# A change to a kernel

A Trainium2 kernel in Tile for eight cores. Each change is traced through the code before it is run; then its result is given, and at the end why.

## The inputs

From the reference program:

~~~python
kernel_name = 'mk_macaron_d1_jaxref_r8_a1b366'
~~~

The reference program's inputs, by name, type and shape, before any split over the cores:

~~~text
L0_attn_x: bfloat16 [2, 1024, 512]
L0_attn_Wq: bfloat16 [512, 512]
L0_attn_bq: bfloat16 [512]
L0_attn_Wk: bfloat16 [512, 512]
L0_attn_bk: bfloat16 [512]
L0_attn_Wv: bfloat16 [512, 512]
L0_attn_bv: bfloat16 [512]
L0_attn_Wo: bfloat16 [512, 512]
L0_attn_bo: bfloat16 [512]
L0_ffn_gate: bfloat16 [8, 16]
L0_ffn_kernel: bfloat16 [512, 512]
L0_ffn_bias: bfloat16 [512]
L0_ffn_lora_A: bfloat16 [16, 32, 512]
L0_ffn_lora_B: bfloat16 [16, 512, 32]
L0_ffn_lora_A_shared: bfloat16 [32, 512]
L0_ffn_lora_B_shared: bfloat16 [512, 32]
~~~

## The kernel

This version passes the check below. Parts that the changes do not touch are left out, as marked.

~~~python
import numpy as np
import ml_dtypes
from concourse import mybir
import concourse.bass as bass
AF = mybir.ActivationFunctionType
OP = mybir.AluOpType
BF = mybir.dt.bfloat16
F32 = mybir.dt.float32
# ... lines 9 to 15 stand in the diff
SUM_MIN = float(np.float32(np.exp(-70.0)))
ONE2 = float(np.array([0x3F803F80], np.uint32).view(np.float32)[0])
def input_shard_spec():
    return {
        "L0_attn_Wq": (AX, None),
        "L0_attn_Wk": (AX, None),
        "L0_attn_Wv": (AX, None),
        "L0_attn_Wo": (None, AX),
        "L0_ffn_lora_A": (None, None, AX),
        "L0_ffn_lora_B": (None, AX, None),
        "L0_ffn_lora_A_shared": (None, AX),
# ... lines 27 to 40 stand in the diff
    t[:, C_EV + 1] = np.where((p // 16) % 2 == 1, QSUM, -1.0)
# ... lines 42 to 55 stand in the diff
    t[:, 0:128] = (p[:, None] // 16) == (p[None, :] // 16)
    t[:, 128:136] = (p[:, None] // 16) == np.arange(8)[None, :]
    return t
def full_mask_table():
    R = np.arange(8)[None, :, None, None, None, None]
    q = np.arange(64)[:, None, None, None, None, None]
    Bk = np.arange(4)[None, None, None, :, None, None]
    r = np.arange(8)[None, None, None, None, :, None]
    j = np.arange(16)[None, None, None, None, None, :]
    m = np.where(128 * Bk + 16 * r + j > 128 * (q // 16) + 16 * R + q % 16, -1e30, 0.0)
    return np.concatenate([np.zeros_like(m), m], 2).astype(np.float32).reshape(64, 8 * 1024)
def dram_const(nc, arr, name):
    a = np.ascontiguousarray(arr.astype(ml_dtypes.bfloat16))
    h = nc.inline_tensor(a.view(np.uint8), name=name)
    return h.bitcast(BF)
def kernel(tc, ins, outs):
# ... lines 72 to 83 stand in the diff
    btab = dram_const(nc, block_table(), "btab")
    ftab = dram_const(nc, full_mask_table(), "ftab")
    PE, ACT, DVE, POOL = nc.tensor, nc.scalar, nc.vector, nc.gpsimd
    def T(shape, dt, name):
        return sb.tile(shape, dt, name=name)
    def PM(shape, dt=F32):
        return ps_m.tile(shape, dt, name="misc")
    nc.scalar.preload_act_table_set("natural_log_exp_and_others")
    pid = nc.sync.partition_id()
    ct = T([128, C_N], BF, "ct")
    x = [T([128, 512], BF, f"x{t}") for t in range(2)]
    kern = T([128, 4, 512], BF, "kern")
# ... lines 96 to 100 left out
    wraw = {n: T([64, 512], BF, f"raw{n}") for n in "kqv"}
    wo = T([128, 4, 64], BF, "wo")
    msk = T([128, 128], BF, "msk")
# ... lines 104 to 110 stand in the diff
    def load_x(t):
        for b in range(2):
            nc.sync.dma_start(
                out=x[t][64 * b:64 * b + 64, :],
                in_=X[b].rearrange("(B r) d -> B r d", B=8)[4 * t:4 * t + 4, bass.ds(pid * 16, 16), :])
# ... lines 116 to 133 stand in the diff
    shift = T([128, 1], F32, "shift")
    DVE.memset(shift[:], -SHIFT)
    ones = T([128, 128], BF, "ones")
# ... lines 137 to 149 stand in the diff
    DVE.memset(V32[0][:].bitcast(F32)[:, :, :, 8:16], ONE2)
    for t in range(2):
# ... lines 152 to 154 left out
    WT = {n: T([128, 4, 8, 64], BF, f"WT{n}") for n in "kqv"}
    Wo_all = T([64, 8, 512], BF, "Wo_all")
    Wo_p = T([128, 4, 512], BF, "Wo_p")
# ... lines 158 to 161 left out
    with tc.collective(
            replica_groups=G8, sems=37,
            shared_outs=[A_all[:], B_all[:], Wo_all[:], u_all[:]] + [WT[n][:] for n in "kqv"]
# ... lines 165 to 167 left out
        def bcast(dst, src, pat, **sizes):
            s = next(semi)
# ... lines 170 to 193 stand in the diff
                PE.matmul(gp[:, 8 * k:8 * k + 8], lhsT=ct[0:16, C_E + 128 * k:C_E + 128 * (k + 1)], rhs=gt[:], start=True, stop=True)
            gps = T([128, 4, 2, 2, 2], BF, "gps")
            DVE.tensor_copy(gps[:].rearrange("p k t b j -> p k b t j"), gp[:].rearrange("p (k b t j) -> p k b t j", k=4, b=2, t=2))
            gflat = gps[:].rearrange("p k t b j -> p k (t b j)")
            for k, eng in ((0, DVE), (2, POOL)):
                eng.tensor_tensor(gsel[:, k:k + 2], gflat[:, k:k + 2].unsqueeze(3).broadcast_to([128, 2, 8, 32]),
                                  ct[:, C_DE:C_DE + 32].unsqueeze(1).unsqueeze(1).broadcast_to([128, 2, 8, 32]), OP.mult)
        def a_prep():
            apz = PP([64, 288])
            for k in range(4):
                PE.matmul(apz[:, 0:256], lhsT=la[:, k, :], rhs=gsel[:, k].rearrange("p g r -> p (g r)"), start=(k == 0), stop=(k == 3))
            PE.matmul(apz[:, 256:288], lhsT=asd[:], rhs=ident[0:32, 0:32], start=True, stop=True, skip_group_check=True)
            ACT.copy(asrc[:], apz[:])
            bcast(A_all[:], asrc[:], "R (p s) f -> S (R p) s f", s=4, p=16)
        def b_prep1():
            lbp = PP([128, 4, 64], BF)
# ... lines 210 to 215 stand in the diff
        def b_prep2():
            bp = PP([128, 2, 64])
            for t in range(2):
                for k in range(4):
                    PE.matmul(bp[:, t, :], lhsT=gsel[:, k, 4 * t:4 * t + 4, :].rearrange("p g r -> p (g r)"), rhs=lbt[:, k, :], start=(k == 0), stop=(k == 3))
            ACT.copy(bsrc[:, 0:2, :], bp[:])
            bcast(B_all[:], bsrc[:], "R p c o -> S p R c o")
        def wprep(n):
            wp = PP([128, 4, 64], BF)
            wv = wraw[n][:].rearrange("d (p s) -> d s p", s=4)
            for s in range(4):
                PE.transpose(wp[:, s, :], wv[:, s], ident[0:64, 0:64])
            ws = T([128, 4, 64], BF, f"wsrc{n}")
# ... lines 229 to 235 stand in the diff
            ws = T([64, 512], BF, "wosrc")
            DVE.tensor_copy(ws[:], wp[:].rearrange("p t o -> p (t o)"))
            bcast(Wo_all[:], ws[:], "R p o -> S p R o")
# ... lines 239 to 245 stand in the diff
            h = T([128, 4, 128], BF, f"h{key}")
            hT = T([128, 4, 128], BF, f"hT{key}")
            R = slice(lo, hi)
            yield "L"
# ... lines 250 to 257 stand in the diff
            yield "L"
# ... lines 259 to 268 stand in the diff
            for s in range(4):
                PE.transpose(hp[s // 2][:, s % 2, lo:hi] if fast else hp[0][:, s, lo:hi], h[R, s, :], ident[R, lo:hi])
            yield "L"
            if fast:
                DVE.tensor_copy(hT[:, 0:2, R], hp[0][:, :, R])
                ACT.copy(hT[:, 2:4, R], hp[1][:, :, R])
            elif cp is ACT:
                ACT.copy(hT[:, :, R], hp[0][:, :, R])
# ... lines 277 to 290 stand in the diff
            up = PM([128, 2, 128])
            um = sb.tile([128, 128], BF, name=f"um{t}")
            for s in range(4):
                PE.matmul(up[:, 0, R], lhsT=A_all[:, s, 128 * t:128 * t + 128], rhs=hT[:, s, R], start=(s == 0), stop=(s == 3))
            for s in range(4):
                PE.matmul(up[:, 1, R], lhsT=A_all[:, s, 160:288], rhs=hT[:, s, R], start=(s == 0), stop=(s == 3), skip_group_check=True)
            yield "L"
            DVE.tensor_tensor(um[:, R], up[:, 0, R], mu[:, R], OP.mult)
            if True:
                DVE.tensor_copy(ust[t][96:128, R], up[96:128, 1, R])
            yield "H"
            for c in range(0, 512, n):
                PE.matmul(fp[R, c:c + n], lhsT=um[:, R], rhs=B_all[:, c // 64:(c + n) // 64, t, :], start=False, stop=False, skip_group_check=True)
                PE.matmul(fp[R, c:c + n], lhsT=ust[t][:, R], rhs=B_all[:, c // 64:(c + n) // 64, 2, :], start=False, stop=True, skip_group_check=True)
            res["fp"] = fp
        x1 = [T([128, 512], F32, f"x1{t}") for t in range(2)]
        x1r = [T([128, 512], F32, f"x1r{t}") for t in range(2)]
        x2 = [T([128, 512], F32, f"x2{t}") for t in range(2)]
# ... lines 309 to 327 stand in the diff
                PE.matmul(kp[:], lhsT=WT["k"][:, s, 2 * hg:2 * hg + 2, :].rearrange("p r d -> p (r d)"), rhs=h2T[:, s, :], start=False, stop=(s == 3))
# ... lines 329 to 448 stand in the diff
                    nlow[0] += 1
                    DVE.reciprocal(rc[:].rearrange("p b u a o -> p (b u a o)"), fl[:])
                    for i in range(B):
# ... lines 452 to 460 stand in the diff
                op[tau, lo] = PM([128, 512])
            PE.matmul(op[tau, lo][lo:hi, :], lhsT=attnT[tau][:, hg, lo:hi], rhs=Wo_p[:, hg, :], start=(hg == 0), stop=(hg == 3))
        def store(tau, b):
            nc.sync.dma_start(out=out[b].rearrange("(B p) d -> p B d", B=8)[:, 4 * tau:4 * tau + 4, :],
                              in_=Y_all[tau][:, 4 * b:4 * b + 4, :])
        def tail(tau, lo, hi):
            res = {}
            R = slice(lo, hi)
            for k in range(2):
                yield "H"
                for hg in range(2 * k, 2 * k + 2):
                    wo_mm(tau, hg, lo, hi)
            yield "L"
            DVE.tensor_tensor(x2[tau][R, :], op[tau, lo][R, :], x1r[tau][R, :], OP.add)
            yield from ln_T(x2[tau][:], f"c{tau}{lo}", lo, hi, res, rstd="pool")
            yield from ffn(res["hT"], tau, lo, hi, res)
            yield "L"
            DVE.scalar_tensor_tensor(yt[tau][R, :], res["fp"][R, :], 0.5, x2[tau][R, :], OP.mult, OP.add)
            c0, c1 = lo // 16, hi // 16
            bcast(Y_all[tau][:, c0:c1, :], yt[tau][R, :], "R (c i) f -> S (R i) c f", c=c1 - c0, i=16)
            for b in range(2):
                if lo <= 64 * b < hi:
                    store(tau, b)
        def last_tail(lo, hi):
            R = slice(lo, hi)
            res = {}
# ... lines 487 to 493 left out
            b = lo // 64
            for c in (0, 256):
                DVE.scalar_tensor_tensor(yt[1][R, c:c + 256], res["fp"][R, c:c + 256], 0.5, x2[1][R, c:c + 256], OP.mult, OP.add)
                bcast(Y_all[1][:, 4 * b:4 * b + 4, c:c + 256], yt[1][R, c:c + 256], "R (c i) f -> S (R i) c f", c=4, i=16)
                nc.sync.dma_start(out=out[b].rearrange("(B p) d -> p B d", B=8)[:, 4:8, c:c + 256],
                                  in_=Y_all[1][:, 4 * b:4 * b + 4, c:c + 256])
        xs = [T([128, 512], BF, "x1hi"), T([128, 512], BF, "x1lo")]
        def split_x1(lo, hi):
            R = slice(lo, hi)
            POOL.tensor_copy(xs[0][R, :], x1r[1][R, :])
# ... lines 504 to 514 stand in the diff
        fsum = T([1, 1], F32, "fsum")
        fall = T([1, 1], F32, "fall")
        def unsafe_qk():
            qm = PM([128, 64])
            for t in range(2):
                for hg in range(4):
                    PE.matmul(qm[:, 32 * t + 8 * hg:32 * t + 8 * hg + 8], lhsT=Qa[t][:, hg], rhs=blk[:, 128:136], start=True, stop=True)
            j1 = T([128, 64], F32, "j1")
            DVE.tensor_scalar(j1[:], qm[:], 0.0, 0.0, OP.add, OP.max, accum_out=qmx[:])
            for t in range(2):
                DVE.tensor_reduce(kmx[:, t:t + 1], Kt[t][:].rearrange("p g i c -> p (g i c)"), mybir.AxisListType.X, OP.max, apply_absolute_value=True)
            DVE.tensor_scalar(viol[:, 0:1], qmx[:], 0.999 * QSUM, None, OP.is_gt)
            DVE.tensor_scalar(viol[:, 1:3], kmx[:], KCLIP, None, OP.is_ge)
        def unsafe_all():
            lmn = T([128, 1], F32, "lmn")
            j3 = T([128, 12], F32, "j3")
            DVE.tensor_scalar(j3[:], low[:], 0.0, 1e30, OP.add, OP.min, accum_out=lmn[:])
            DVE.tensor_scalar(viol[:, 3:4], lmn[:], SUM_MIN, None, OP.is_le)
            f = PM([1, 4])
            PE.matmul(f[:], lhsT=ones[:, 0:1], rhs=viol[:], start=True, stop=True)
            DVE.tensor_reduce(fsum[:], f[:], mybir.AxisListType.X, OP.add)
            bcast(u_all[:], fsum[:], "R p f -> S p (R f)")
        def exact_attention():
            for t, res in ((0, r0), (1, r1)):
                for hg in range(4):
                    k_proj(res["hT"], t, hg, clip=3e38)
# ... lines 541 to 548 stand in the diff
            ot = T([64, 512], BF, "ot")
            mx = T([64, 1], F32, "mx")
# ... lines 551 to 557 stand in the diff
                        S = PP([64, 2, 512])
                        kts = range(1 - tau, 2)
                        for k in kts:
                            for kap in range(4):
                                PE.matmul(S[:, k, 128 * kap:128 * kap + 128], lhsT=Qz[tau][r:r + 32, hg, e, 64 * b:64 * b + 64],
                                          rhs=K_all[tau - 1 + k][r:r + 32, hg].rearrange("p r t -> p (r t)")[:, 4 * b + kap::8],
                                          start=True, stop=True, skip_group_check=True)
                        ks = slice(1 - tau, 2)
                        DVE.tensor_tensor(sm[:, ks], S[:, ks], fm[:, ks], OP.add)
                        DVE.tensor_reduce(mx[:], sm[:, ks], mybir.AxisListType.XY, OP.max)
# ... lines 568 to 580 left out
                        c = 128 * hg + 32 * (H % 4) + 16 * (H % 8 // 4)
                        DVE.tensor_scalar(ot[:, c:c + 16], o[:], sums[:], None, OP.mult)
                    tp = PM([128, 4, 64], BF)
                    for hg in range(4):
                        PE.transpose(tp[:, hg, :], ot[:, 128 * hg:128 * hg + 128], ident[0:64, 0:64])
                    DVE.tensor_copy(attnT[tau][:, :, 64 * b:64 * b + 64], tp[:])
        class Fill:
            def __init__(self, gen):
                self.gen = gen
# ... lines 590 to 625 stand in the diff
        r0, r1 = {}, {}
        def adv(f, k=1):
            for _ in range(k):
                f.step()
        f0, f1 = Fill(front(0, r0)), Fill(front(1, r1))
        warm(6)
        gate_prep()
        adv(f0)
# ... lines 634 to 709 stand in the diff
        with tc.If(unsafe > 0, preferred_fallthrough_block=False):
            exact_attention()
            for t in range(2):
                for _ in tail(t, 0, 128):
                    pass
~~~

## The check

Each version is built for the chip and then run in the instruction-level simulator with its race detector on. The run must end, and the outputs must be finite and agree with the reference within bounds. A version can fail by a data race, a semaphore race, a deadlock, NaN or inf, wrong values, a read of memory that it has not written, or a refusal by the build. The simulator fills memory that was never written with NaN and refuses most reads of bytes that still belong to an earlier tile. Tile gives a tile its slot at its first write; tiles of one tag take their slots in the order in which the code first writes them, while other ready work may be reordered; a deadlock over slots is found when the kernel is built.

## Change 1, to the kernel above

~~~diff
--- before.py
+++ after.py
@@ -9,7 +9,6 @@
 AX = ("core_a", "core_b", "hbm")
 G8 = [list(range(8))]
 EPS = 1e-5
-NW = 1
 SHIFT = 40.0
 KCLIP = 7.0
 QSUM = 16.25
@@ -27,14 +26,14 @@
         "L0_ffn_lora_B_shared": (AX, None),
         "L0_ffn_bias": (AX,),
     }
-C_ID, C_ONE, C_MU, C_DE, C_EV, C_E = 0, 128, 256, 384, 416, 418
+C_ID, C_ID2, C_MU, C_DE, C_EV, C_E = 0, 128, 256, 384, 416, 418
 C_DL = C_E + 512
-C_N = C_DL + 128
+C_N = C_DL + 64
 def const_table():
     p = np.arange(128)
     t = np.zeros((128, C_N), np.float32)
     t[:, C_ID:C_ID + 128] = np.eye(128)
-    t[0, C_ONE:C_ONE + 128] = 1.0
+    t[:, C_ID2:C_ID2 + 128] = 2 * np.eye(128)
     t[:, C_MU:C_MU + 128] = (p[:, None] // 32) == (p[None, :] // 32)
     t[:, C_DE:C_DE + 32] = (p[:, None] % 32) == np.arange(32)[None, :]
     t[:, C_EV] = np.where((p // 16) % 2 == 0, QSUM, -1.0)
@@ -42,14 +41,15 @@
     for k in range(4):
         for n in range(16):
             t[n, C_E + 128 * k:C_E + 128 * (k + 1)] = n == 4 * k + p // 32
-    t[:, C_DL:C_DL + 128] = (p[:, None] % 32) == (p[None, :] % 16)
+    t[:, C_DL:C_DL + 64] = (p[:, None] % 32) == (np.arange(64)[None, :] % 16)
     return t
 def mask_table():
     row = np.arange(128)[:, None, None] % 32
     r = np.arange(8)[None, :, None]
     k = np.arange(128)[None, None, :]
     return np.where((row < 16) & (k > 16 * r + row), -30000.0, 0.0).astype(np.float32).reshape(128, 1024)
-SLOTS = {0: (3, 2), 1: (2, 2), 2: (0, 8), 3: (1, 1)}
+KAPS = ((0, 3), (1, 2))
+SLOTS = {0: (1, 1), 3: (0, 1), 1: (0, 2), 2: (1, 2)}
 def block_table():
     p = np.arange(128)
     t = np.zeros((128, 136), np.float32)
@@ -72,12 +72,11 @@
     nc = tc.nc
     with tc.sbuf_pool(name="sb", bufs=1) as sb, \
             tc.psum_pool(name="ps_s", bufs=2) as ps_s, \
-            tc.psum_pool(name="ps_v", bufs=1) as ps_v, \
-            tc.psum_pool(name="ps_o", bufs=1) as ps_o, \
+            tc.psum_pool(name="ps_v", bufs=2) as ps_v, \
             tc.psum_pool(name="ps_m", bufs=2) as ps_m, \
             tc.manual_schedule():
-        emit(tc, nc, ins, outs[0], sb, ps_s, ps_v, ps_o, ps_m)
-def emit(tc, nc, ins, out, sb, ps_s, ps_v, ps_o, ps_m):
+        emit(tc, nc, ins, outs[0], sb, ps_s, ps_v, ps_m)
+def emit(tc, nc, ins, out, sb, ps_s, ps_v, ps_m):
     X = ins["L0_attn_x"]
     ctab = dram_const(nc, const_table(), "ctab")
     mtab = dram_const(nc, mask_table(), "mtab")
@@ -104,7 +103,7 @@
     blk = T([128, 136], BF, "blk")
     bkz = T([128, 512], BF, "bkz")
     bqk = T([128, 4], BF, "bqk")
-    bv_r = T([128, 512], BF, "bv_r")
+    bvz = T([128, 512], BF, "bvz")
     bo_r = T([128, 512], BF, "bo_r")
     bsrc = T([128, 3, 64], BF, "bsrc")
     V32 = [T([128, 8, 32, 32], BF, f"V32{t}") for t in range(2)]
@@ -116,18 +115,23 @@
     nc.scalar.dma_start(out=gt[:], in_=ins["L0_ffn_gate"][:, :].rearrange("g n -> n g"))
     nc.scalar.dma_start(out=ct[:], in_=ctab[:, :])
     nc.scalar.dma_start(out=la[:], in_=ins["L0_ffn_lora_A"][:, :, :].rearrange("(k n) r i -> (n r) k i", k=4))
-    nc.scalar.dma_start(out=kern[:], in_=ins["L0_ffn_kernel"][:, :].rearrange("(p s) o -> p s o", s=4))
+    for w in (bkz, bvz):
+        POOL.memset(w[:].bitcast(F32), 0.0)
     load_x(0)
     nc.sync.dma_start(out=asd[:], in_=ins["L0_ffn_lora_A_shared"][:, :])
     nc.sync.dma_start(out=lb[:], in_=ins["L0_ffn_lora_B"][:, :, :].rearrange("n o r -> o n r"))
+    nc.sync.dma_start(out=kern[:], in_=ins["L0_ffn_kernel"][:, :].rearrange("(p s) o -> p s o", s=4))
     nc.sync.dma_start(out=bsd[:], in_=ins["L0_ffn_lora_B_shared"][:, :])
     nc.sync.dma_start(out=wraw["k"][:], in_=ins["L0_attn_Wk"][:, :])
     load_x(1)
-    nc.sync.dma_start(out=wraw["q"][:], in_=ins["L0_attn_Wq"][:, :])
-    nc.sync.dma_start(out=wraw["v"][:], in_=ins["L0_attn_Wv"][:, :])
+    for n in "qv":
+        nc.sync.dma_start(out=wraw[n][:], in_=ins[f"L0_attn_W{n}"][:, :])
+    for w, n in ((bkz, "k"), (bvz, "v")):
+        nc.sync.dma_start(out=w[0:1, :], in_=ins[f"L0_attn_b{n}"][:].rearrange("(a d) -> a d", a=1))
+    nc.sync.dma_start(out=blk[:], in_=btab[:, :])
     nc.sync.dma_start(out=msk[:], in_=mtab[:, bass.ds(pid * 128, 128)])
-    nc.sync.dma_start(out=blk[:], in_=btab[:, :])
     nc.sync.dma_start(out=wo[:], in_=ins["L0_attn_Wo"][:, :].rearrange("(t p) d -> p t d", p=128))
+    nc.sync.dma_start(out=bo_r[:], in_=ins["L0_attn_bo"][:].rearrange("(a d) -> a d", a=1).broadcast_to([128, 512]))
     ident = ct[:, C_ID:C_ID + 128]
     mhalf = T([128, 1], F32, "mhalf")
     DVE.memset(mhalf[:], -0.5)
@@ -137,13 +141,11 @@
     DVE.memset(ones[:].bitcast(F32), ONE2)
     epsT = T([128, 1], F32, "epsT")
     DVE.memset(epsT[:], EPS)
+    lnh = T([128, 1], F32, "lnh")
+    DVE.memset(lnh[:], float(np.log(0.5)))
     DVE.memset(bsrc[:], 0.0)
     POOL.dma_start(out=bsrc[0:1, 2, :], in_=ins["L0_ffn_bias"][:].rearrange("(a d) -> a d", a=1))
     POOL.dma_start(out=bqk[:], in_=ins["L0_attn_bq"][:].rearrange("(h p) -> p h", p=128))
-    POOL.memset(bkz[:], 0.0)
-    POOL.dma_start(out=bkz[0:1, :], in_=ins["L0_attn_bk"][:].rearrange("(a d) -> a d", a=1))
-    POOL.dma_start(out=bv_r[:], in_=ins["L0_attn_bv"][:].rearrange("(a d) -> a d", a=1).broadcast_to([128, 512]))
-    POOL.dma_start(out=bo_r[:], in_=ins["L0_attn_bo"][:].rearrange("(a d) -> a d", a=1).broadcast_to([128, 512]))
     ust = [T([128, 128], BF, f"ust{t}") for t in range(2)]
     wrm = T([128, 512], BF, "wrm")
     DVE.memset(wrm[:], 0.0)
@@ -170,24 +172,28 @@
             n = cc.remote_dma_broadcast_einops(dst, src, remote_sem=s, repeat=pat, **(dict(sizes=sizes) if sizes else {}))
             cc.wait_inc(s, n, acquire=[dst])
         bqf = T([128, 4], F32, "bqf")
+        bq4 = T([128, 4], F32, "bq4")
         thr = T([128, 2], F32, "thr")
+        par = T([128, 2], BF, "par")
+        parf = T([128, 2], F32, "parf")
         mu = ct[:, C_MU:C_MU + 128]
         gsel = T([128, 4, 8, 32], BF, "gsel")
         lbt = T([128, 4, 64], BF, "lbt")
         asrc = T([64, 288], BF, "asrc")
         def smalls():
             POOL.tensor_copy(bqf[:], bqk[:])
+            POOL.tensor_scalar(bq4[:], bqf[:], 0.25, None, OP.mult)
             POOL.tensor_copy(thr[:], ct[:, C_EV:C_EV + 2])
-        pvb = ps_v.tile([128, 8, 64], F32, name="pvb")
-        dmy = []
+            POOL.tensor_scalar(par[:], ct[:, C_EV:C_EV + 2], 0.0, None, OP.is_gt)
+            POOL.tensor_scalar(parf[:], ct[:, C_EV:C_EV + 2], 0.0, None, OP.is_gt)
         def warm(n, cols=512):
-            w = pvb[:].rearrange("p s q -> p (s q)")
+            w = PO([128, 512])
             for _ in range(n):
                 PE.matmul(w[:, 0:cols], lhsT=wrm[:, 0:128], rhs=wrm[:, 0:cols], start=True, stop=True, skip_group_check=True)
         def PP(shape, dt=F32):
             return ps_s.tile(shape, dt, name="S")
         def PO(shape, dt=F32):
-            return ps_o.tile(shape, dt, name="op")
+            return ps_v.tile(shape, dt, name="pv")
         def gate_prep():
             gp = PP([128, 32])
             for k in range(4):
@@ -210,6 +216,7 @@
             for k in range(4):
                 PE.transpose(lbp[:, k, :], lb[:, 4 * k:4 * k + 4, :].rearrange("o n r -> o (n r)"), ident[0:64, 0:64])
             ACT.copy(lbt[:], lbp[:])
+        def b_prep1s():
             bsp = PP([128, 64], BF)
             PE.transpose(bsp[96:128, :], bsd[:], ident[0:64, 0:64])
             ACT.copy(bsrc[96:128, 2, :], bsp[96:128, :])
@@ -229,7 +236,6 @@
             ACT.copy(ws[:], wp[:])
             bcast(WT[n][:], ws[:], "R p s d -> S p s R d")
         def woprep():
-            yield "H"
             wp = PM([64, 4, 128], BF)
             for t in range(4):
                 PE.transpose(wp[:, t, :], wo[:, t, :], ident)
@@ -239,7 +245,7 @@
             for h in range(4):
                 for u in range(2):
                     nc.sync.dma_start(out=Wo_p[32 * h + 16 * u:32 * h + 16 * u + 16, :, :], in_=Wo_all[16 * h:16 * h + 16, u::2, :])
-        def ln_T(xin, key, lo, hi, res, PM=PM, cp=DVE, rstd="act", fast=False):
+        def ln_T(xin, key, lo, hi, res, PM=PM, cp=DVE, rstd="act", fast=False, twice=False):
             st = T([128, 6], F32, f"st{key}")
             mv = T([128, 2], F32, f"mv{key}")
             rs = T([128, 1], F32, f"rs{key}")
@@ -250,8 +256,8 @@
             DVE.bn_stats(st[R, :], xin[R, :])
             DVE.bn_aggr(mv[R, :], st[R, :])
             if rstd == "act":
-                ACT.activation(rs[R, :], mv[R, 1:2], AF.Ln, bias=epsT[R, :])
-                ACT.activation(rs[R, :], rs[R, :], AF.Exp, scale=-0.5)
+                ACT.activation(rs[R, :], mv[R, 1:2], AF.Ln, bias=epsT[R, :], scale=0.25 if twice else 1.0)
+                ACT.activation(rs[R, :], rs[R, :], AF.Exp, scale=-0.5, bias=lnh[R, :] if twice else 0.0)
             else:
                 DVE.tensor_scalar(rs[R, :], mv[R, 1:2], EPS, None, OP.add)
                 POOL.tensor_tensor(rs[R, :], rs[R, :], mhalf[R, :], OP.pow)
@@ -259,10 +265,8 @@
             xv = xin[R, :].rearrange("t (p s) -> t s p", s=4)
             hp = [PM([128, 2, 128], BF), PM([128, 2, 128], BF)] if fast else [PM([128, 4, 128], BF)]
             if fast:
-                nm = T([128, 1], F32, f"nm{key}")
-                DVE.tensor_scalar(nm[R, :], mv[R, 0:1], rs[R, :], -1.0, OP.mult, OP.mult)
-                DVE.tensor_scalar(h[R, 0:2, :], xv[:, 0:2], mv[R, 0:1], rs[R, :], OP.subtract, OP.mult)
-                ACT.activation(h[R, 2:4, :], xv[:, 2:4], AF.Identity, bias=nm[R, :], scale=rs[R, :])
+                for k in range(2):
+                    DVE.tensor_scalar(h[R, 2 * k:2 * k + 2, :], xv[:, 2 * k:2 * k + 2], mv[R, 0:1], rs[R, :], OP.subtract, OP.mult)
             else:
                 DVE.tensor_scalar(h[R, :, :], xv, mv[R, 0:1], rs[R, :], OP.subtract, OP.mult)
             yield "H"
@@ -277,14 +281,16 @@
             else:
                 DVE.tensor_copy(hT[:, :, R], hp[0][:, :, R])
             res["hT"] = hT
-        def ffn(hT, t, lo, hi, res, act=False, PF=PM, PM=PM, halves=1):
+        def ffn(hT, t, lo, hi, res, act=False, PF=PM, PM=PM, halves=1, resid=None):
             R = slice(lo, hi)
             yield "H"
             fp = PF([128, 512])
             n = 512 // halves
+            if resid is not None:
+                PE.matmul(fp[R, :], lhsT=ct[R, C_ID2 + lo:C_ID2 + hi], rhs=resid, start=True, stop=False, skip_group_check=True)
             for s in range(4):
                 for c in range(0, 512, n):
-                    PE.matmul(fp[R, c:c + n], lhsT=hT[:, s, R], rhs=kern[:, s, c:c + n], start=(s == 0 and c == 0), stop=False, skip_group_check=True)
+                    PE.matmul(fp[R, c:c + n], lhsT=hT[:, s, R], rhs=kern[:, s, c:c + n], start=(s == 0 and c == 0 and resid is None), stop=False, skip_group_check=True)
                 if s == 1:
                     yield "H"
             yield "H"
@@ -309,19 +315,23 @@
         yt = [T([128, 512], BF, f"y{t}") for t in range(2)]
         Qz = [T([128, 4, 2, 128], BF, f"Qz{t}") for t in range(2)]
         Qr = [T([128, 4, 128], BF, f"Qr{t}") for t in range(2)]
+        Qm = [T([128, 4, 128], BF, f"Qm{t}") for t in range(2)]
         Qa = [T([128, 4, 128], BF, f"Qa{t}") for t in range(2)]
         Kt = [T([128, 4, 16, 8], BF, f"Kt{t}") for t in range(2)]
         Vt = [T([128, 512], BF, f"Vt{t}") for t in range(2)]
         attnT = [T([128, 4, 128], BF, f"attnT{t}") for t in range(2)]
-        Pm = [T([128, 2, 512], BF, f"Pm{i}") for i in range(4)]
+        Pm = [T([128, 4, 256], BF, f"Pm{i}") for i in range(4)]
         def front(t, res):
             pools = dict(PM=PP) if t else {}
             yield from ln_T(x[t][:], f"a{t}", 0, 128, res, cp=ACT if t else DVE, **pools)
-            yield from ffn(res["hT"], t, 0, 128, res, act=True, PF=PO if t else PM, **pools)
-            yield "L"
-            DVE.scalar_tensor_tensor(x1[t][:], res["fp"][:], 0.5, x[t][:], OP.mult, OP.add)
-            yield from ln_T(x1[t][:], f"b{t}", 0, 128, res, fast=(t == 0), cp=ACT)
-        def k_proj(h2T, t, hg, clip=KCLIP):
+            yield from ffn(res["hT"], t, 0, 128, res, act=True, PF=PO if t else PM, resid=x[t][:], **pools)
+            if t:
+                yield "L"
+                ACT.mul(x1[t][:], res["fp"][:], 0.5)
+                yield from ln_T(x1[t][:], f"b{t}", 0, 128, res, rstd="pool")
+            else:
+                yield from ln_T(res["fp"][:], f"b{t}", 0, 128, res, fast=True, twice=True)
+        def k_proj(h2T, t, hg, clip=KCLIP, PM=PM):
             kp = PM([128, 128])
             PE.matmul(kp[:], lhsT=bkz[:, 128 * hg:128 * hg + 128], rhs=ones[:], start=True, stop=False)
             for s in range(4):
@@ -329,120 +339,122 @@
             DVE.tensor_scalar(Kt[t][:, hg].rearrange("p i c -> p c i"), kp[:].rearrange("p (c i) -> p c i", c=8), clip, -clip, OP.min, OP.max)
             if clip == KCLIP:
                 bcast(K_all[t][:, hg], Kt[t][:, hg].rearrange("p i c -> p (i c)"), "R p t -> S p R t")
-        def q_proj(h2T, t, hg):
+        def q_proj(h2T, t, hg, PM=PM, act=False):
             qp = PM([128, 128])
             for s in range(4):
                 PE.matmul(qp[:], lhsT=WT["q"][:, s, 2 * hg:2 * hg + 2, :].rearrange("p r d -> p (r d)"), rhs=h2T[:, s, :], start=(s == 0), stop=(s == 3))
-            DVE.tensor_scalar(Qr[t][:, hg], qp[:], bqf[:, hg:hg + 1], 0.25, OP.add, OP.mult)
+            if act:
+                ACT.activation(Qr[t][:, hg], qp[:], AF.Identity, bias=bq4[:, hg:hg + 1], scale=0.25)
+            else:
+                DVE.tensor_scalar(Qr[t][:, hg], qp[:], bqf[:, hg:hg + 1], 0.25, OP.add, OP.mult)
             DVE.tensor_scalar(Qa[t][:, hg].bitcast(mybir.dt.uint16), Qr[t][:, hg].bitcast(mybir.dt.uint16), 0x7FFF, None, OP.bitwise_and)
-        def q_check(t, hg):
+        def q_check(t, hg, pool=False):
             l1 = PM([128, 128])
             PE.matmul(l1[:], lhsT=blk[:, 0:128], rhs=Qa[t][:, hg], start=True, stop=True)
+            if pool:
+                DVE.scalar_tensor_tensor(Qm[t][:, hg], l1[:], QSUM, Qr[t][:, hg], OP.is_le, OP.mult)
+                POOL.tensor_tensor(Qz[t][:, hg], Qm[t][:, hg].unsqueeze(1).broadcast_to([128, 2, 128]),
+                                   par[:].unsqueeze(2).broadcast_to([128, 2, 128]), OP.mult)
+                return
             for e in range(2):
                 DVE.scalar_tensor_tensor(Qz[t][:, hg, e], l1[:], thr[:, e:e + 1], Qr[t][:, hg], OP.is_le, OP.mult)
-        def v_proj(h2T, t, lo, hi):
+        def v_proj(h2T, t, lo, hi, act=False):
             vp = PM([128, 512])
+            PE.matmul(vp[:, 0:hi - lo], lhsT=ones[:], rhs=bvz[:, lo:hi], start=True, stop=False)
             for s in range(4):
-                PE.matmul(vp[:, 0:hi - lo], lhsT=h2T[:, s, :], rhs=WT["v"][:, s].rearrange("p r d -> p (r d)")[:, lo:hi], start=(s == 0), stop=(s == 3))
-            DVE.tensor_tensor(Vt[t][:, lo:hi], vp[:, 0:hi - lo], bv_r[:, lo:hi], OP.add)
+                PE.matmul(vp[:, 0:hi - lo], lhsT=h2T[:, s, :], rhs=WT["v"][:, s].rearrange("p r d -> p (r d)")[:, lo:hi], start=False, stop=(s == 3))
+            if act:
+                ACT.copy(Vt[t][:, lo:hi], vp[:, 0:hi - lo])
+            else:
+                DVE.tensor_copy(Vt[t][:, lo:hi], vp[:, 0:hi - lo])
         def v_bcast(t, hg):
             bcast(V_all[t][:, :, 128 * hg:128 * hg + 128], Vt[t][:, 128 * hg:128 * hg + 128], "R (c i) d -> S (R i) c d", c=8, i=16)
         def v_wide(t, hg):
             POOL.tensor_copy(V32[t][:, :, 8 * hg:8 * hg + 8, 0:16], V_all[t][:, :, 128 * hg:128 * hg + 128].rearrange("p c (h d) -> p c h d", d=16))
-        def qkv0(res):
-            h2T = res["hT"]
-            for hg in range(4):
-                yield "H"
-                k_proj(h2T, 0, hg)
-                v_proj(h2T, 0, 128 * hg, 128 * hg + 128)
-                v_bcast(0, hg)
-                q_proj(h2T, 0, hg)
-                if hg:
-                    q_check(0, hg - 1)
-                    v_wide(0, hg - 1)
-            yield "L"
-            q_check(0, 3)
-            v_wide(0, 3)
-        def q1(res):
-            for hg in range(4):
-                yield "H"
-                q_proj(res["hT"], 1, hg)
-                if hg:
-                    q_check(1, hg - 1)
-            yield "L"
-            q_check(1, 3)
-        def kv1(res):
-            h2T = res["hT"]
-            for hg in range(4):
-                yield "H"
-                k_proj(h2T, 1, hg)
-                v_proj(h2T, 1, 128 * hg, 128 * hg + 128)
-                v_bcast(1, hg)
-                if hg:
-                    v_wide(1, hg - 1)
-            yield "L"
-            v_wide(1, 3)
+        def k0(hg, **kw):
+            k_proj(r0["hT"], 0, hg, **kw)
+        def q0(hg, **kw):
+            q_proj(r0["hT"], 0, hg, **kw)
+        def v0(hg, act=False):
+            v_proj(r0["hT"], 0, 128 * hg, 128 * hg + 128, act=act)
+            v_bcast(0, hg)
+        def k1(hg):
+            k_proj(r1["hT"], 1, hg)
+        def v1(hg):
+            v_proj(r1["hT"], 1, 128 * hg, 128 * hg + 128)
+            v_bcast(1, hg)
+        def q1(hg):
+            q_proj(r1["hT"], 1, hg)
         cnt = [0]
+        def kaps(kind, kk):
+            return (2 * kk, 2 * kk + 1) if kind == "main" else KAPS[kk]
+        def slots(v, kap, *e):
+            s0, st = SLOTS[kap]
+            return v.rearrange("p (s e i) -> p s e i", e=2, i=16)[(slice(None), slice(s0, s0 + st * (3 - kap) + 1, st)) + e]
         def s_mm(tau, g):
-            hg, half, b, kind = g
-            S = ps_s.tile([128, 2, 512], F32, name="S")
+            hg, b, kind, kk = g
+            S = ps_s.tile([128, 4, 256], F32, name="S")
             kt = 0 if (tau == 0 or kind == "main") else 1
             if kind == "rest":
-                for j in range(2):
-                    r = 32 * (2 * half + j)
-                    PE.matmul(S[:, j, 0:128], lhsT=msk[r:r + 32, :], rhs=ct[r:r + 32, C_DL:C_DL + 128], start=True, stop=False, skip_group_check=True)
-            for kap in range(4):
-                for j in range(2):
-                    r = 32 * (2 * half + j)
+                for j in (0, 2, 1, 3):
+                    PE.matmul(S[:, j, 0:64], lhsT=msk[32 * j:32 * j + 32, :], rhs=ct[32 * j:32 * j + 32, C_DL:C_DL + 64], start=(j % 2 == 0), stop=False, skip_group_check=True)
+            for n, kap in enumerate(kaps(kind, kk)):
+                for j in (0, 2, 1, 3):
+                    r = 32 * j
                     lhsT = K_all[kt][r:r + 32, hg].rearrange("p r t -> p (r t)")[:, 4 * b + kap::8]
                     if kind == "main":
-                        PE.matmul(S[:, j, 128 * kap:128 * kap + 128], lhsT=lhsT, rhs=Qz[tau][r:r + 32, hg, :, 64 * b:64 * b + 64], start=True, stop=True, skip_group_check=True)
+                        PE.matmul(S[:, j, 128 * n:128 * n + 128], lhsT=lhsT, rhs=Qz[tau][r:r + 32, hg, :, 64 * b:64 * b + 64], start=True, stop=True, skip_group_check=True)
                     else:
-                        s0, st = SLOTS[kap]
-                        n = 4 - kap
-                        o = S[:, j, 0:320].rearrange("p (s e i) -> p s e i", e=2, i=16)[:, s0:s0 + st * (n - 1) + 1:st]
-                        PE.matmul(o, lhsT=lhsT, rhs=Qz[tau][r:r + 32, hg, :, 64 * b + 16 * kap:64 * b + 64].rearrange("p e (c i) -> p c e i", i=16), start=False, stop=(kap == 3), skip_group_check=True)
+                        PE.matmul(slots(S[:, j, 0:160], kap), lhsT=lhsT, rhs=Qz[tau][r:r + 32, hg, :, 64 * b + 16 * kap:64 * b + 64].rearrange("p e (c i) -> p c e i", i=16), start=False, stop=(n == 1), skip_group_check=True)
             return S
         def exp_(tau, g, S):
-            kind = g[3]
             P = Pm[cnt[0] % 4]
             cnt[0] += 1
-            n = 512 if kind == "main" else 320
+            n = 256 if g[2] == "main" else 160
             ACT.activation(P[:, :, 0:n], S[:, :, 0:n], AF.Exp, bias=shift[:])
             return P
-        pvc = [0]
+        acc = {}
+        pend = []
         nlow = [0]
         low = T([128, 12], F32, "low")
         def pv_mm(tau, g, P):
-            hg, half, b, kind = g
-            hq = 2 * hg + half
-            slot = hq if tau else pvc[0] % 8
+            hg, b, kind, kk = g
+            if tau == 0:
+                key = hg
+                slot0 = 2 * b
+            else:
+                key = 10 + 2 * b + hg // 2
+                slot0 = 2 * (hg % 2)
+            if key not in acc:
+                acc[key] = PO([128, 4, 64])
+            pvb = acc[key]
             vt = 0 if (tau == 0 or kind == "main") else 1
-            first = tau == 0 or (kind == "main" and hq == 0)
-            for kap in range(4):
-                for h in range(4):
-                    j, e = h // 2, h % 2
-                    c = 4 * b + kap
-                    lhsT = V32[vt][:, c, 4 * hq + h, :]
-                    if kind == "main":
-                        rhs = P[:, j, 128 * kap + 64 * e:128 * kap + 64 * e + 64]
-                        n = 4
-                    else:
-                        s0, st = SLOTS[kap]
-                        n = 4 - kap
-                        rhs = P[:, j, 0:320].rearrange("p (s e i) -> p s e i", e=2, i=16)[:, s0:s0 + st * (n - 1) + 1:st, e, :]
-                    o = pvb[32 * h:32 * h + 32, slot, 16 * (4 - n):64]
-                    PE.matmul(o, lhsT=lhsT, rhs=rhs, start=(first and kap == 0), stop=(kind == "rest" and kap == 3), skip_group_check=True, tile_position=(0, 32 * h))
-            if kind == "rest":
-                pvc[0] += 1
-                m = 4 if tau == 0 else 2
-                if slot % m == m - 1:
-                    k = (slot // m) % 2
-                    B = m // 2
+            opens = kk == 0 and (b == 0 if tau == 0 else kind == "main" and hg % 2 == 0)
+            for n, kap in enumerate(kaps(kind, kk)):
+                for half in range(2):
+                    for h in range(4):
+                        j, e = 2 * half + h // 2, h % 2
+                        if kind == "main":
+                            rhs = P[:, j, 128 * n + 64 * e:128 * n + 64 * e + 64]
+                            q0 = 0
+                        else:
+                            rhs = slots(P[:, j, 0:160], kap, e)
+                            q0 = 16 * kap
+                        PE.matmul(pvb[32 * h:32 * h + 32, slot0 + half, q0:64], lhsT=V32[vt][:, 4 * b + kap, 8 * hg + 4 * half + h, :], rhs=rhs,
+                                  start=(opens and n == 0 and half == 0), stop=(kind == "rest" and kk == 1 and n == 1), skip_group_check=True, tile_position=(0, 32 * h))
+            if kind == "rest" and kk == 1 and (tau or b):
+                pend.append((tau, hg, b, pvb, slot0))
+        def norms():
+            while pend:
+                tau, hg, b, pvb, slot0 = pend.pop()
+                if True:
+                    k = hg % 2
+                    B = 1 if tau else 2
+                    slots_ = slice(slot0, slot0 + 2) if tau else slice(0, 4)
                     tr = T([128, B, 2, 2, 32], F32, f"tr{tau}{k}")
                     rc = T([128, B, 2, 2, 1], F32, f"rc{tau}{k}")
                     tn = T([128, B, 2, 2, 16], BF, f"tn{tau}{k}")
-                    DVE.transpose(tr[:].rearrange("p b u a q -> p (b u a q)"), pvb[:, slot + 1 - m:slot + 1, :].rearrange("p u q -> p (u q)"))
+                    DVE.transpose(tr[:].rearrange("p b u a q -> p (b u a q)"), pvb[:, slots_, :].rearrange("p u q -> p (u q)"))
                     sums = tr[:, :, :, :, 16:17].rearrange("p b u a o -> p (b u a o)")
                     fl = T([128, 4 * B], F32, f"fl{tau}{k}")
                     DVE.tensor_scalar(fl[:], sums, SUM_MIN, 1e30, OP.max, OP.min, accum_out=low[:, nlow[0]:nlow[0] + 1])
@@ -452,9 +464,6 @@
                         DVE.tensor_tensor(tn[:, i].rearrange("p a u d -> p u a d"), tr[:, i, :, :, 0:16], rc[:, i].broadcast_to([128, 2, 2, 16]), OP.mult)
                     q0 = 64 * b if tau else 0
                     DVE.transpose(attnT[tau][:, hg, q0:q0 + 64 * B], tn[:].rearrange("p b a u d -> p (b a u d)"))
-        def stoke(n):
-            for _ in range(n):
-                PE.matmul(dmy[0][:], lhsT=wrm[:, 0:128], rhs=wrm[:], start=True, stop=True, skip_group_check=True)
         op = {}
         def wo_mm(tau, hg, lo, hi):
             if hg == 0:
@@ -504,11 +513,11 @@
             POOL.tensor_tensor(xs[1][R, :], x1r[1][R, :], xs[0][R, :], OP.subtract)
         def last_res(lo, hi):
             R = slice(lo, hi)
-            op[1, lo] = PO([128, 512])
+            op[1, lo] = PM([128, 512])
             for k in range(2):
                 PE.matmul(op[1, lo][R, :], lhsT=ident[R, R], rhs=xs[k][R, :], start=(k == 0), stop=False, skip_group_check=True)
         def last_wo(hg, lo, hi):
-            PE.matmul(op[1, lo][lo:hi, :], lhsT=attnT[1][:, hg, lo:hi], rhs=Wo_p[:, hg, :], start=False, stop=(hg == 3), skip_group_check=True)
+            PE.matmul(op[1, lo][lo:hi, :], lhsT=attnT[1][:, hg, lo:hi], rhs=Wo_p[:, hg, :], start=False, stop=(hg == HGS[-1]), skip_group_check=True)
         qmx = T([128, 1], F32, "qmx")
         kmx = T([128, 2], F32, "kmx")
         viol = T([128, 4], BF, "viol")
@@ -541,8 +550,6 @@
                 bcast(K_all[t][:], Kt[t][:].rearrange("p g i c -> p g (i c)"), "R p g t -> S p g R t")
             fm = T([64, 2, 512], BF, "fm")
             nc.sync.dma_start(out=fm[:].rearrange("p t k -> p (t k)"), in_=ftab[:, bass.ds(pid * 1024, 1024)])
-            par = T([128, 2], F32, "par")
-            DVE.tensor_scalar(par[:], thr[:], 0.0, None, OP.is_gt)
             sm = T([64, 2, 512], F32, "sm")
             pe = T([64, 2, 512], BF, "pe")
             pt = T([128, 8, 64], BF, "pt")
@@ -551,7 +558,7 @@
             sums = T([64, 1], F32, "sums")
             for tau in range(2):
                 for e in range(2):
-                    DVE.tensor_scalar(Qz[tau][:, :, e], Qr[tau][:], par[:, e:e + 1], None, OP.mult)
+                    DVE.tensor_scalar(Qz[tau][:, :, e], Qr[tau][:], parf[:, e:e + 1], None, OP.mult)
                 for b in range(2):
                     for H in range(32):
                         hg, r, e = H // 8, 32 * (H % 8 // 2), H % 2
@@ -590,36 +597,39 @@
                 self.kind = next(gen, None)
             def step(self):
                 self.kind = next(self.gen, None)
-        def attention(work, streams, hooks):
+        def attention(work, streams, plan):
             Ss, Ps = {}, {}
             n = len(work)
             live = []
-            dmy.append(PO([128, 512]))
-            def step(kinds):
+            def step():
                 while live and live[0].kind is None:
                     live.pop(0)
-                if live and live[0].kind in kinds:
+                if live:
+                    k = live[0].kind
                     live[0].step()
+                    return k
+                return None
+            def fill(t):
+                fs = plan.get(t, [])
+                for f in fs:
+                    f()
+                step()
+                norms()
             for i in range(2):
                 Ss[i] = s_mm(*work[i])
             for p in range(n // 2):
                 live += [Fill(f) for f in streams.get(p, [])]
                 i = 2 * p
-                main = work[i][1][3] == "main"
                 Ps[i] = exp_(*work[i], Ss[i])
                 if i + 2 < n:
                     Ss[i + 2] = s_mm(*work[i + 2])
-                step("HL" if main else "L")
+                pv_mm(*work[i], Ps[i])
+                fill(2 * p)
                 Ps[i + 1] = exp_(*work[i + 1], Ss[i + 1])
                 if i + 3 < n:
                     Ss[i + 3] = s_mm(*work[i + 3])
-                pv_mm(*work[i], Ps[i])
                 pv_mm(*work[i + 1], Ps[i + 1])
-                if p < 19:
-                    stoke(NW)
-                for f in hooks.get(p, []):
-                    f()
-                step("HL")
+                fill(2 * p + 1)
             for f in live:
                 while f.kind:
                     f.step()
@@ -634,76 +644,88 @@
         warm(2)
         a_prep()
         b_prep1()
+        adv(f0)
+        adv(f0)
+        b_prep1s()
+        smalls()
+        b_prep2()
+        adv(f0)
         warm(2)
-        smalls()
-        POOL.memset(V32[1][:].bitcast(F32)[:, :, :, 8:16], ONE2)
-        adv(f0)
-        warm(2)
-        adv(f0)
-        b_prep2()
-        warm(1)
-        adv(f0)
-        adv(f1)
         adv(f0, 2)
         adv(f1)
+        adv(f0)
+        adv(f0)
         wprep("k")
-        adv(f0)
         adv(f1)
         adv(f0)
+        wprep("q")
+        wprep("v")
         adv(f1)
         adv(f0)
-        wprep("q")
-        adv(f0)
+        adv(f1)
+        woprep()
         adv(f1, 2)
-        wprep("v")
-        adv(f0)
+        adv(f1)
+        adv(f0)
+        ACT.mul(x1[0][:], r0["fp"][:], 0.5)
+        adv(f0)
+        adv(f0)
+        adv(f1)
+        POOL.memset(V32[1][:].bitcast(F32)[:, :, :, 8:16], ONE2)
+        k0(0, PM=PP)
+        q0(0, PM=PP, act=True)
+        v0(0, act=True)
+        q_check(0, 0)
         adv(f1)
         adv(f1)
-        adv(f1)
-        warm(1)
-        adv(f0)
-        adv(f0)
-        adv(f0)
-        q0 = Fill(qkv0(r0))
-        adv(f1)
-        adv(q0)
-        adv(f1)
-        warm(1)
-        adv(q0)
-        adv(f1)
-        warm(1)
-        adv(f1, 2)
-        Q1 = Fill(q1(r1))
-        adv(Q1)
-        def seq(*gens):
-            for g in gens:
-                yield from g() if callable(g) else g
-        def rest(f):
-            while f.kind:
-                yield f.kind
-                f.step()
+        k0(1, PM=PP)
+        q0(1, PM=PP, act=True)
+        v0(1, act=True)
+        q_check(0, 1)
+        v_wide(0, 0)
         def residuals():
-            yield "L"
             POOL.tensor_tensor(x1r[0][:], x1[0][:], bo_r[:], OP.add)
             POOL.tensor_tensor(x1r[1][:], x1[1][:], bo_r[:], OP.add)
             split_x1(64, 128)
-            yield "L"
-            unsafe_qk()
+        HGS = (0, 2, 1, 3)
         work = []
         for hg in range(4):
             for b in range(2):
-                for half in range(2):
-                    work.append((0, (hg, half, b, "rest")))
+                for kk in range(2):
+                    work.append((0, (hg, b, "rest", kk)))
         for b in range(2):
             for kind in ("main", "rest"):
-                for hg in range(4):
-                    for half in range(2):
-                        work.append((1, (hg, half, b, kind)))
-        hooks = {19: [lambda: last_res(64, 128)]}
-        for hg in range(3):
-            hooks[21 + hg] = [lambda hg=hg: last_wo(hg, 64, 128)]
-        attention(work, {0: [seq(rest(q0), woprep, rest(Q1), lambda: kv1(r1), residuals)], 9: [tail(0, 0, 128)], 16: [tail(1, 0, 64)]}, hooks)
-        last_wo(3, 64, 128)
+                for hg in HGS:
+                    for kk in range(2):
+                        work.append((1, (hg, b, kind, kk)))
+        F = lambda f, *a, **k: (lambda: f(*a, **k))
+        plan = {
+            0: [F(v_wide, 0, 1), F(k0, 2)],
+            1: [F(q0, 2)],
+            2: [F(v0, 2), F(adv, f1)],
+            3: [F(q_check, 0, 2, True), F(k0, 3)],
+            4: [F(q0, 3)],
+            5: [F(v0, 3), F(v_wide, 0, 2)],
+            6: [F(q_check, 0, 3, True), F(adv, f1)],
+            8: [F(adv, f1, 2), F(v_wide, 0, 3)],
+            10: [F(q1, 0)],
+            12: [F(q_check, 1, 0, True), F(q1, 2)],
+            14: [F(q_check, 1, 2, True), F(q1, 1)],
+            16: [F(q_check, 1, 1, True), F(q1, 3)],
+            17: [F(k1, 0)],
+            18: [F(q_check, 1, 3, True), F(v1, 0)],
+            19: [F(k1, 2), F(v1, 2), F(v_wide, 1, 0)],
+            20: [F(k1, 1)],
+            21: [F(v1, 1), F(k1, 3), F(v_wide, 1, 2)],
+            22: [F(v1, 3)],
+            23: [F(v_wide, 1, 1)],
+            25: [F(v_wide, 1, 3), residuals],
+            27: [unsafe_qk],
+        }
+        attention(work, {12: [tail(0, 0, 128)], 16: [tail(1, 0, 64)]}, plan)
+        last_res(64, 128)
+        for hg in HGS:
+            last_wo(hg, 64, 128)
         last_tail(64, 128)
         DVE.tensor_reduce(fall[:], u_all[:], mybir.AxisListType.X, OP.max)
         unsafe = nc.values_load(fall[0:1, 0:1].bitcast(mybir.dt.int32), skip_runtime_bounds_check_because="only compared with 0")
~~~

### Trace

1. Hunks in order.
 - `NW` goes; `C_ONE` becomes `C_ID2` (2·I); the `C_DL` block shrinks to 64 columns; `SLOTS` is renumbered and `KAPS` added.
 - Pools: `ps_o` goes and `ps_v` gets 2 buffers.
 - `bv_r` becomes `bvz`; loads are reordered; `lnh`, `bq4`, `parf`, `Qm` are new, and `par` moves out of `exact_attention` and becomes BF.
 - `warm` writes `PO` tiles.
 - `ln_T` gains `twice`; `ffn` gains `resid`.
 - The k/q/v projections take pools and ACT variants.
 - `s_mm`, `exp_` and `pv_mm` use `[128, 4, 256]` scores; `norms` is split out.
 - `last_res` moves to `PM`; the startup order and the `plan` table are new.

2. PSUM space. An S tile is 4·256·4 = 4096 B, two banks; two buffers make 4. `pv` takes 2 and `misc` takes 2. The total is 8 of 8, so it fits.

3. Constants. `C_N` = 930 + 64 = 994, and both `ct` and the table use it. The slot arithmetic with `slice(s0, s0 + st * (3 - kap) + 1, st)` gives kap 0 slots 1–4, kap 3 slot 0, kap 1 slots 0, 2, 4 and kap 2 slots 1, 3. Each `kk` fills all five slots, 160 columns. The diagonal blocks are slots 0 and 1, the 64 columns that the mask matmul covers. `exp_` over 0:160 reads only written columns.

4. Bias buffers. `POOL.memset(w[:].bitcast(F32), 0.0)` writes all of `bkz` and `bvz` before `w[0:1, :]` is loaded, and Tile orders the overlap. `ones` against a single nonzero row adds the bias. `bo_r`, `par`, `parf` and `bq4` are written before their readers; their POOL operands are in SBUF.

5. Does the scaled LN give the same value? `fp` = 2x + ffn = 2·x1. With `scale=0.25` the variance becomes that of x1, and `bias=lnh` multiplies by 0.5; (fp − mean)·rs equals the old h. The resid matmul opens the bank, and the kernel matmuls have start False when `resid` is set.

6. Can `fp` of front 0 block its own `misc` slot? Yields number 1–4 in `ln_T`, 5–9 in `ffn`, 10–13 in the second `ln_T`. The advance after the f1 group reaches yield 12, where h is computed; then `ACT.mul(x1[0][:], r0["fp"][:], 0.5)` comes, and only the next advance does the transposes into the two `hp` tiles. Every reader of `fp` thus stands before `hp[1]` needs its slot. `woprep` comes earlier, while `fp` is held, but `up` has been read by then and Tile takes a slot from the free pool. No cycle.

7. Front 1 has `fp` in the `pv` tag. Before attention it reaches yield 11, past `ACT.mul(x1[1][:], ...)`. The plan advances it at 2, 6 and twice at 8, so `r1["hT"]` exists before `q1(0)` at 10.

8. Plan against use. `s_mm` runs two items ahead. Item 8 (hg 2) is issued at 6: K at 0, `q_check` at 3. Item 12 at 10: `q_check(0, 3)` at 6. Item 16 at 14: `q_check(1, 0)` at 12. Item 22 at 20: `q_check(1, 3)` at 18. Rest item 24 at 22: `k1(0)` at 17. Its PV at 24 has `v_wide(1, 0)` at 19; item 30 has `v_wide(1, 3)` at 25. `residuals` at 25 precedes the x1r read at fill 26. All closed.

9. Accumulators. For tau 0, one `pv` tile per hg opens at b 0, kk 0, half 0; each of four h starts its own quadrant, and later slots find clear bits and overwrite. For tau 1, keys 10 and 11 are alive together, two slots. Key 12 opens at item 32, after `norms` for items 29 and 31. `pend` yields 4 + 8 = 12 columns of `low`, matching its width 12.

10. Score banks. In `S[:, j, ...]`, j = 0 and 1 cover bytes 0–2047 (first bank), and j = 2 and 3 the second. The operands start at `r = 32 * j` with 32 contraction rows, so j is also the row tile: 0, 32, 64, 96. Do the bits survive? `start=(j % 2 == 0)` clears each bank once before j = 1 or 3 writes disjoint columns; main matmuls are single and clearing leaves data. Values close.

11. What orders the two row tiles inside one bank? First trip, item 0 (rest, kk 0): the mask matmuls run j = 0 (row tile 0, bank A), j = 2 (row tile 64, bank B), j = 1 (row tile 32, bank A), j = 3 (bank B). Then kap 0 repeats the sequence with 4·32 = 128 columns per matmul. In the old code j ranged over 2 and each j had 512 columns, a bank of its own, so a bank held one row tile between two exp reads.

12. The Trainium skill (TensorE) states that matmuls on different row groups run concurrently, starts about 4 ns apart; 128 warm columns take about 53 ns. With j = 0 at 0 ns, j = 2 at 4 and j = 1 at 8, j = 1 would write bank A while j = 0 still does. The alternating order puts only one matmul between them, and no 128-row matmul separates them. The skill's PSUM page says different row tiles may not access one bank at the same time, that software must synchronise them, and that measured cases raise a collision. All 128 output partitions are written, so the quadrants coincide.

13. Does Tile add the missing wait? Its documented bank tracking gives two TensorE instructions queue order only, and names exactly this case as unsafe, asking for a separate PSUM tile per row tile. No printed line adds a dependency. Main items repeat it: item 16 writes 128 columns per j, at n = 0 and 1. The last items, 46 and 47, are rest items like item 0.

14. Remaining places. `last_res` uses 64 rows, and `last_wo` then 128 rows that overlap them, so those do not run side by side. In `pv_mm` all rows are used and only column tiles differ, which the skill allows in one bank. `last_tail`'s middle lines are left out.

15. Weighing. Values, slots and plan order close. The one unclosed access is the pair j = 0 and j = 1 (likewise 2 and 3) in one bank from two row tiles, present in every score item. Whether the simulator overlaps these matmuls closely enough to report it is less certain. The forecast is a PSUM bank conflict, with a pass as the main alternative.

Verdict before the run: it fails with a data race (chance of passing: 46 in 100).

### Result

The version failed with a data race.

~~~text
concourse.bass_interp.WorkerRaceCondition: Worker process crashed during simulation: 7 (exit code 1), 8 (exit code 1)
Worker 7 raised bass_rust.PsumBankConflict: PSUM bank conflict (core 6): PE WRITE(S_493) and the earlier PE WRITE(S_493) both use PSUM bank 0, partitions 0-31, and nothing orders them: the earlier instruction is PE instruction #242 and engine PE is only synchronized with PE instructions through #228. PSUM collision: two Tensor Engine matmuls from different row tiles (stationary operands at SBUF partitions 0 and 32, tiling mode 32x128) write the same PSUM bank quadrant (partitions 0-127 and 0-127) without ordering. The PE array runs different row tiles of one tiling mode concurrently; on trn2 t [cut]
Prior Instruction I-494 :  PE Matmult out=[dt.float32@S_493_set:[[1024, 128], [1, 64]]] in=[dt.bfloat16@ct_111_set+930:[[994, 32], [1, 64]], dt.bfloat16@msk_124_set:[[128, 32], [1, 128]]] start_tensor_calc=True stop_tensor_calc=False tile_size=(32, 128) tile_position=(0, 0) ldweights=False  layer=timed_kernel
Current Instruction I-496 :  PE Matmult out=[dt.float32@S_493_set+256:[[1024, 128], [1, 64]]] in=[dt.bfloat16@ct_111_set+32738:[[994, 32], [1, 64]], dt.bfloat16@msk_124_set+4096:[[128, 32], [1, 128]]] start_tensor_calc=False stop_tensor_calc=False tile_size=(32, 128) tile_position=(32, 0) ldweights=False  layer=timed_kernel
Prior Instruction Traceback:
File "kernel.py", line 78, in kernel
emit(tc, nc, ins, outs[0], sb, ps_s, ps_v, ps_m)
File "kernel.py", line 725, in emit
attention(work, {12: [tail(0, 0, 128)], 16: [tail(1, 0, 64)]}, plan)
File "kernel.py", line 619, in attention
Ss[i] = s_mm(*work[i])
File "kernel.py", line 400, in s_mm
PE.matmul(S[:, j, 0:64], lhsT=msk[32 * j:32 * j + 32, 
~~~

## Trying a fix

Steps 10 to 13 found this fault. The message names it: PE instruction #242, `S_493` at offset 0 with `tile_position=(0, 0)`, and I-496 at `+256` with `(32, 0)`, are the mask matmuls of j = 0 and j = 1. Both write PSUM bank 0, and PE is synchronized only through #228.

~~~diff
--- before.py
+++ after.py
@@ -49,6 +49,5 @@
     k = np.arange(128)[None, None, :]
     return np.where((row < 16) & (k > 16 * r + row), -30000.0, 0.0).astype(np.float32).reshape(128, 1024)
-KAPS = ((0, 3), (1, 2))
-SLOTS = {0: (1, 1), 3: (0, 1), 1: (0, 2), 2: (1, 2)}
+SLOTS = {0: (3, 2), 1: (2, 2), 2: (0, 8), 3: (1, 1)}
 def block_table():
     p = np.arange(128)
@@ -321,5 +320,5 @@
         Vt = [T([128, 512], BF, f"Vt{t}") for t in range(2)]
         attnT = [T([128, 4, 128], BF, f"attnT{t}") for t in range(2)]
-        Pm = [T([128, 4, 256], BF, f"Pm{i}") for i in range(4)]
+        Pm = [T([128, 2, 512], BF, f"Pm{i}") for i in range(4)]
         def front(t, res):
             pools = dict(PM=PP) if t else {}
@@ -387,6 +386,4 @@
             q_proj(r1["hT"], 1, hg)
         cnt = [0]
-        def kaps(kind, kk):
-            return (2 * kk, 2 * kk + 1) if kind == "main" else KAPS[kk]
         def slots(v, kap, *e):
             s0, st = SLOTS[kap]
@@ -394,22 +391,24 @@
         def s_mm(tau, g):
             hg, b, kind, kk = g
-            S = ps_s.tile([128, 4, 256], F32, name="S")
+            S = ps_s.tile([128, 2, 512], F32, name="S")
             kt = 0 if (tau == 0 or kind == "main") else 1
             if kind == "rest":
-                for j in (0, 2, 1, 3):
-                    PE.matmul(S[:, j, 0:64], lhsT=msk[32 * j:32 * j + 32, :], rhs=ct[32 * j:32 * j + 32, C_DL:C_DL + 64], start=(j % 2 == 0), stop=False, skip_group_check=True)
-            for n, kap in enumerate(kaps(kind, kk)):
-                for j in (0, 2, 1, 3):
-                    r = 32 * j
+                for j in range(2):
+                    r = 32 * (2 * kk + j)
+                    for c in (0, 64):
+                        PE.matmul(S[:, j, c:c + 64], lhsT=msk[r:r + 32, :], rhs=ct[r:r + 32, C_DL:C_DL + 64], start=(c == 0), stop=False, skip_group_check=True)
+            for kap in range(4):
+                for j in range(2):
+                    r = 32 * (2 * kk + j)
                     lhsT = K_all[kt][r:r + 32, hg].rearrange("p r t -> p (r t)")[:, 4 * b + kap::8]
                     if kind == "main":
-                        PE.matmul(S[:, j, 128 * n:128 * n + 128], lhsT=lhsT, rhs=Qz[tau][r:r + 32, hg, :, 64 * b:64 * b + 64], start=True, stop=True, skip_group_check=True)
+                        PE.matmul(S[:, j, 128 * kap:128 * kap + 128], lhsT=lhsT, rhs=Qz[tau][r:r + 32, hg, :, 64 * b:64 * b + 64], start=True, stop=True, skip_group_check=True)
                     else:
-                        PE.matmul(slots(S[:, j, 0:160], kap), lhsT=lhsT, rhs=Qz[tau][r:r + 32, hg, :, 64 * b + 16 * kap:64 * b + 64].rearrange("p e (c i) -> p c e i", i=16), start=False, stop=(n == 1), skip_group_check=True)
+                        PE.matmul(slots(S[:, j, 0:320], kap), lhsT=lhsT, rhs=Qz[tau][r:r + 32, hg, :, 64 * b + 16 * kap:64 * b + 64].rearrange("p e (c i) -> p c e i", i=16), start=False, stop=(kap == 3), skip_group_check=True)
             return S
         def exp_(tau, g, S):
             P = Pm[cnt[0] % 4]
             cnt[0] += 1
-            n = 256 if g[2] == "main" else 160
+            n = 512 if g[2] == "main" else 320
             ACT.activation(P[:, :, 0:n], S[:, :, 0:n], AF.Exp, bias=shift[:])
             return P
@@ -431,16 +430,15 @@
             vt = 0 if (tau == 0 or kind == "main") else 1
             opens = kk == 0 and (b == 0 if tau == 0 else kind == "main" and hg % 2 == 0)
-            for n, kap in enumerate(kaps(kind, kk)):
-                for half in range(2):
-                    for h in range(4):
-                        j, e = 2 * half + h // 2, h % 2
-                        if kind == "main":
-                            rhs = P[:, j, 128 * n + 64 * e:128 * n + 64 * e + 64]
-                            q0 = 0
-                        else:
-                            rhs = slots(P[:, j, 0:160], kap, e)
-                            q0 = 16 * kap
-                        PE.matmul(pvb[32 * h:32 * h + 32, slot0 + half, q0:64], lhsT=V32[vt][:, 4 * b + kap, 8 * hg + 4 * half + h, :], rhs=rhs,
-                                  start=(opens and n == 0 and half == 0), stop=(kind == "rest" and kk == 1 and n == 1), skip_group_check=True, tile_position=(0, 32 * h))
+            for kap in range(4):
+                for h in range(4):
+                    j, e = h // 2, h % 2
+                    if kind == "main":
+                        rhs = P[:, j, 128 * kap + 64 * e:128 * kap + 64 * e + 64]
+                        q0 = 0
+                    else:
+                        rhs = slots(P[:, j, 0:320], kap, e)
+                        q0 = 16 * kap
+                    PE.matmul(pvb[32 * h:32 * h + 32, slot0 + kk, q0:64], lhsT=V32[vt][:, 4 * b + kap, 8 * hg + 4 * kk + h, :], rhs=rhs,
+                              start=(opens and kap == 0), stop=(kind == "rest" and kap == 3), skip_group_check=True, tile_position=(0, 32 * h))
             if kind == "rest" and kk == 1 and (tau or b):
                 pend.append((tau, hg, b, pvb, slot0))
~~~

With `kk` choosing two row tiles, each j has a 2 KiB bank of its own, and the exp read separates items. S stays at two banks per buffer, 8 of 8 in all; the 48 items, the plan and the 12 columns of `low` keep their numbers. Ten slots fill 320 columns, and two 64-column mask matmuls cover diagonal slots 0 to 3. The remaining risk is a second fault in attention or the tails, which the run never reached. Chance of passing: 72 in 100.

The patched version passed the check.

In this run the simulator reported no unordered pair of row tiles; the patched version was not run on a chip. The patch cures the fault. It gives up the `KAPS` split: an item now holds two row tiles with all four kaps, as before the change. No hunk was tested alone. The forecast's "attention or the tails, which the run never reached" is too wide: the failing run stopped inside `attention`, at its first `s_mm`.

## Why change 1 failed

The deciding rule is on the Trainium skill's PSUM page: different row tiles of one tiling mode may not write one bank quadrant at once, and software must order them. Tile gives two TensorE instructions queue order only. Before the change, 2048 bytes per j gave each row tile of a score tile its own bank. On a chip the same fault is expected: the page measured error 1004 at four or more fp32 columns, and these matmuls write 64; this kernel on a chip is not run.

The trace in hindsight. The forecast was right, by the real cause. Steps 10 to 13 decided it, and they hold.

The failing run settles step 15's doubt: the simulator does report the unordered pair.

To carry over. When a change repacks PSUM tiles for matmuls with fewer than 128 contraction rows, compute which bank each row tile writes, and check that no two row tiles write one bank quadrant with nothing that orders their writes.
